# A change to a kernel

A Trainium2 kernel in raw Bass. Each change is traced through the code before it is run; then its result is given, and at the end why.

## The inputs

From the reference program:

~~~python
kernel_name = 'mk_gnn_preln_d4_gnn_r8_c3aec7'
~~~

The reference program's inputs, by name, type and shape:

~~~text
x: float32 [1250, 512]
src: int32 [20000]
dst: int32 [20000]
edge_type_2: int32 [20000]
node_vec1: float32 [1250, 1]
L0_gnn_f_w1: float32 [64, 16]
L0_gnn_f_b1: float32 [16]
L0_gnn_f_w2: float32 [16, 16]
L0_gnn_f_b2: float32 [16]
L0_gnn_s1_w: float32 [4, 16, 512]
L0_gnn_s1_b: float32 [4, 512]
L0_gnn_b1_w: float32 [4, 16, 512]
L0_gnn_b1_b: float32 [4, 512]
L0_gnn_wq: float32 [4, 512, 512]
L0_gnn_bq: float32 [4, 512]
L0_gnn_wk: float32 [4, 512, 512]
L0_gnn_bk: float32 [4, 512]
L0_gnn_wv: float32 [4, 512, 512]
L0_gnn_bv: float32 [4, 512]
L0_gnn_wo: float32 [4, 512, 512]
L0_gnn_bo: float32 [4, 512]
L0_gnn_s2_w: float32 [4, 16, 512]
L0_gnn_s2_b: float32 [4, 512]
L0_gnn_b2_w: float32 [4, 16, 512]
L0_gnn_b2_b: float32 [4, 512]
L0_gnn_m_w1: float32 [4, 512, 512]
L0_gnn_m_b1: float32 [4, 512]
L0_gnn_m_w2: float32 [4, 512, 512]
L0_gnn_m_b2: float32 [4, 512]
L1_gnn_wc: float32 [512, 512]
L1_gnn_wn: float32 [512, 512]
L1_gnn_bias: float32 [512]
L2_gnn_basis1: float32 [30, 512, 512]
L2_gnn_att1: float32 [2, 30]
L2_gnn_gate_w1: float32 [2, 512, 1]
L2_gnn_root1: float32 [512, 512]
L2_gnn_bias1: float32 [512]
L2_gnn_basis2: float32 [30, 512, 512]
L2_gnn_att2: float32 [2, 30]
L2_gnn_gate_w2: float32 [2, 512, 1]
L2_gnn_root2: float32 [512, 512]
L2_gnn_bias2: float32 [512]
L3_gnn_label: int32 [1]
L3_gnn_W1_l: float32 [512, 512]
L3_gnn_W1_r: float32 [512, 512]
L3_gnn_b1: float32 [512]
L3_gnn_W2_l: float32 [512, 512]
L3_gnn_W2_r: float32 [512, 512]
L3_gnn_b2: float32 [512]
~~~

## The kernel

This version passes the check below. Parts that the changes do not touch are left out, as marked.

~~~python
from contextlib import ExitStack
import numpy as np
import concourse.bass as bass
from concourse import mybir
F32, F32R, F16, BF16 = mybir.dt.float32, mybir.dt.float32r, mybir.dt.float16, mybir.dt.bfloat16
I32 = mybir.dt.int32
ALU, ACT, AX = mybir.AluOpType, mybir.ActivationFunctionType, mybir.AxisListType
N, D, E = 1250, 512, 20000
P = 125
T = N // P
KD = D // 128
HEADS, BLOCKS, BASES = 4, 4, 30
DH = D // HEADS
COND, FREQS = 16, 32
EC = E // P
BUCKETS = 2 * T
RUNS = 4
PLACE = T * N + 12
GROUP, STEPS = 512, 4
GROUPS = (E + BUCKETS * (GROUP - 1)) // GROUP
SLOTS = GROUPS * STEPS
QUARTER = 314
HALF = 2 * QUARTER
HALVES = (0, N - HALF)
COLS = ((0, 418), (418, 416), (834, 416))
WIDE = ((0, 512), (512, 512), (1024, 226))
EPS = 1e-5
BIG = 1.0e30
PREP = (10, 20, 30)
COND_AT = (40, 43, 46)
class Job:
    def __init__(self, slot, full, reuse, emptied):
        self.slot, self.full, self.reuse, self.emptied = slot, full, reuse, emptied
class Walk:
    def __init__(self):
        self.n, self.i, self.per = 0, None, 0
    def enter(self, i, per):
        self.i, self.per = i, per
    def leave(self):
        self.n, self.i = self.n + (BLOCKS - 1) * self.per, None
    def take(self):
        n, self.n = self.n, self.n + 1
        if self.i is None:
            return Job(n % 2, n + 1, n // 2 or None, n // 2 + 1)
        a, b = self.i * self.per, self.i * (self.per // 2)
        return Job(n % 2, a + (n + 1), b + n // 2, b + (n // 2 + 1))
def at(i, per, k):
    return k if i is None else i * per + k
def plan_block(w):
    g = {"proj": {}, "mrow": {}, "den": {}, "out": {}}
    def project(h):
        if h < HEADS:
            g["proj"][h] = [w.take() for _ in range(6)]
    def max_row(h):
        if h < HEADS:
            g["mrow"][h] = [w.take() for _ in range(3)]
    project(0)
    g["v"] = [w.take() for _ in range(T)]
    project(1)
    max_row(0)
    for h in range(HEADS):
        project(h + 2)
        max_row(h + 1)
        g["den"][h] = w.take()
        g["out"][h] = [w.take() for _ in range(T)]
    g["up"] = [w.take() for _ in range(3 * KD)]
    g["down"] = [w.take() for _ in range(T)]
    return g
_w = Walk()
plan_block(_w)
LIN_PER_BLOCK = _w.n
def plan_post(w):
    g = {}
    def tiles(*names):
        for name in names:
            g[name] = [w.take() for _ in range(T)]
    def woven(*names):
        for name in names:
            g[name] = []
        for _ in range(T):
            for name in names:
                g[name].append(w.take())
# ... lines 83 to 95 left out
    woven(("mean3", 1), ("self3", 1))
    return g
class Score:
    def __init__(self, n, kind, h, j, before):
        self.n, self.slot, self.kind, self.h, self.j, self.before = n, n % 2, kind, h, j, before
def plan_scores():
    out, last = [], [None, None]
    def add(kind, h, j):
        s = Score(len(out), kind, h, j, last[len(out) % 2])
        last[s.slot] = s
        out.append(s)
    for j in range(2 * T):
        add("max", 0, j)
    for h in range(HEADS):
        for j in range(2 * T):
            add("exp", h, j)
            if h + 1 < HEADS:
                add("max", h + 1, j)
    return out
SCORES = {(s.kind, s.h, s.j): s for s in plan_scores()}
SCORES_PER_BLOCK = len(SCORES)
EXPS = MAXES = HEADS * 2 * T
def build(nc, a, out):
    stack = ExitStack()
    with stack:
        def sem(name):
            return stack.enter_context(nc.semaphore(name))
        def sb_in(ctx):
            return lambda name, shape, dt: ctx.enter_context(nc.sbuf_tensor(name, shape, dt))
        sb = sb_in(stack)
        ct2_d = nc.dram_tensor("ct2_d", (N, N), F16, kind="Internal").ap()
        crow_d = nc.dram_tensor("crow_d", (N, N), F16, kind="Internal").ap()
        x = sb("x", [P, T, D], F32)
        yT = sb("yT", [128, KD, N], F32)
        big = sb("big", [128, T * D], F32)
        vrow = big[0:P, :].rearrange("p (t d) -> p t d", d=D)
        hidT = big[:, 0:KD * N].rearrange("p (k n) -> p k n", n=N)
        w = [sb(f"w{s}", [128, KD, D], F32) for s in range(3)]
        ident = sb("ident", [128, 128], F32)
# ... lines 135 to 144 left out
        ps = stack.enter_context(nc.psum_tensor("ps", [128, 8 * 512], F32))
        def in_banks(p, c0):
            return ps[0:p, c0:c0 + 1024].rearrange("p (b n) -> p b n", n=512)[:, :, 0:QUARTER]
        def in_quarters(rows):
            return rows.rearrange("p (b n) -> p b n", n=QUARTER)
        def lin_ps(job, parts, n, c0=0):
            return ps[0:parts, 3072 + 512 * job.slot + c0:3072 + 512 * job.slot + c0 + n]
        def score_ps(slot):
            return in_banks(P, slot * 1024)
        o_ps = ps[:, 2048:3072]
        o_halves = in_banks(128, 2048)
        def scale_ps(t):
            return ps[0:P, (t % 2) * 1024:(t % 2) * 1024 + D]
        def turn_ps(t):
            return ps[:, (t % 2) * 1024 + 512:(t % 2) * 1024 + 1024].rearrange("p (k n) -> p k n", k=KD)
        lin_full = sem("lin_full")
        lin_empty = [sem(f"lin_empty{s}") for s in range(2)]
        consts_set = sem("consts_set")
        edges_in = sem("edges_in")
        payload_ready = sem("payload_ready")
        ecount_ready = sem("ecount_ready")
        tri_done = sem("tri_done")
        slot_hot_ready = sem("slot_hot_ready")
        row_hot_ready = sem("row_hot_ready")
        edge_placed = sem("edge_placed")
        carry_ready = sem("carry_ready")
        onehot_ready = sem("onehot_ready")
        onehot_used = sem("onehot_used")
        group_full = sem("group_full")
        run_ready = sem("run_ready")
        bucket_placed = sem("bucket_placed")
        ct2_out = [sem(f"ct2_out{t}") for t in range(T // 2)]
        ct_ready = sem("ct_ready")
        crow_ps_full = sem("crow_ps_full")
        crow_copied = sem("crow_copied")
        mneg_ready = sem("mneg_ready")
        crow_out = [sem(f"crow_out{s}") for s in range(4)]
        pre_in = sem("pre_in")
        phase_ready = sem("phase_ready")
        emb_ready = sem("emb_ready")
        silu_ready = sem("silu_ready")
        zexp_ready = sem("zexp_ready")
        var_ready = sem("var_ready")
        rstd_ready = sem("rstd_ready")
        norm_ready = sem("norm_ready")
        xn_ready = sem("xn_ready")
        x0_ready = sem("x0_ready")
        scale_full = sem("scale_full")
        stage_in = sem("stage_in")
        cw_ready = sem("cw_ready")
        cond_hi = sem("cond_hi")
        scaled_ready = sem("scaled_ready")
        turn_full = sem("turn_full")
        turned_ready = sem("turned_ready")
        blk_done = sem("blk_done")
        blkc_in = sem("blkc_in")
        w_in = [sem(f"w_in{s}") for s in range(3)]
        hi_ready = sem("hi_ready")
        score_full = sem("score_full")
        exp_done = sem("exp_done")
        max_done = sem("max_done")
        neg_max_ready = sem("neg_max_ready")
        prob_ready = sem("prob_ready")
        pv_done = sem("pv_done")
        psum_done = sem("psum_done")
        o_copied = sem("o_copied")
        xbias_done = sem("xbias_done")
        out_done = sem("out_done")
        sums_read = sem("sums_read")
        keep = ExitStack()
        sk = sb_in(keep)
        typed = sk("typed", [P, PLACE], I32)
        def per_node_rows(dt, half):
            return typed[:, half * (PLACE // 2):(half + 1) * (PLACE // 2)].bitcast(dt)[:, 0:T * N].rearrange("p (t n) -> p t n", n=N)
        ct, typed1, mneg = per_node_rows(F16, 0), per_node_rows(F16, 1), per_node_rows(BF16, 1)
        condS = sk("condS", [128, N + 2], F32R)
        fw1 = sk("fw1", [2 * FREQS, COND], F32)
        fw2 = sk("fw2", [COND, 128], F32)
        fb1 = sk("fb1", [COND, 1], F32)
        fb2 = sk("fb2", [128, 1], F32)
        freq = sk("freq", [2 * FREQS, 1], F32)
        quarter = sk("quarter", [2 * FREQS, 1], F32)
        noise = yT[0:2 * FREQS, 0, :]
        turns = yT[0:2 * FREQS, 1, :]
        whole = yT[0:2 * FREQS, 2, :]
        emb = yT[0:2 * FREQS, 3, :]
        z = hidT[0:COND, 0, :]
        zexp = hidT[0:COND, 1, :]
        silu = hidT[0:COND, 2, :]
        adj = ExitStack()
        sa = sb_in(adj)
        onehot_src = sa("onehot_src", [128, 4, N], F16)
        onehot_dst = sa("onehot_dst", [128, 2, STEPS, P], F16)
        col_iota = sa("col_iota", [128, N], F16)
        run = sa("run", [P, RUNS, N], F16)
        row_hot = sa("row_hot", [P, 4, 128], F16)
        slot_hot = sa("slot_hot", [P, 4, 2, SLOTS], F16)
        carry = sa("carry", [P, 2, P], F16)
        crow = sa("crow", [P, 4, N], F16)
        ident16 = sa("ident16", [P, P], F16)
        esrc = sa("esrc", [P, EC], I32)
        edst = sa("edst", [P, EC], I32)
        etyp = sa("etyp", [P, EC], I32)
        key = sa("key", [P, EC], F32)
        thr = sa("thr", [P, BUCKETS + 1], F32)
        ge = yT[0:P, :, :].rearrange("p k n -> p (k n)")[:, 0:(BUCKETS + 1) * EC].rearrange("p (b c) -> p b c", c=EC)
        oh = sa("oh", [P, BUCKETS, EC], F32)[:]
        incl = big[0:P, 0:BUCKETS * EC].rearrange("p (b c) -> p b c", c=EC)
        zero = sa("zero", [128, 1], F32)
        bsum = sa("bsum", [P, EC], F32)
        src1 = sa("src1", [P, EC], F32)
        dst1 = sa("dst1", [P, EC], F32)
        cnt = sa("cnt", [P, BUCKETS], F32)
        tri = sa("tri", [P, P], F32)
        ones_sq = sa("ones_sq", [P, 128], F32)
        toti = sa("toti", [128, BUCKETS], I32)
        ngr = sa("ngr", [128, BUCKETS], F32)
        egr = sa("egr", [128, BUCKETS], F32)
        base = sa("base", [P, BUCKETS], F32)
        base2 = sa("base2", [P, BUCKETS], F32)
        pos = sa("pos", [P, EC], F32)
        posi = sa("posi", [P, EC], I32)
        ia = sa("ia", [P, EC], I32)
# ... lines 268 to 301 left out
        so = sb_in(post)
        so("ct_place", [P, PLACE], F16)
        pieces = so("pieces", [P, 2, T, D], F32R)
        counts_r = so("counts_r", [P, 2, T, P], F32R)
        ct2 = so("ct2", [P, T, N], F16)
        agg = so("agg", [P, T, D], F32)
        ring = [so(f"basis{s}", [128, D], F32) for s in range(3)]
        py = so("py", [P, 2, D], F32)
        att_w = big[:, KD * N:KD * N + 4 * BASES].rearrange("p (a r b) -> p a r b", a=2, r=2)
        gate_w = so("gate_w", [128, 2, KD, 2], F32)
        gate = so("gate", [P, T, 2], F32)
        per_node = stats[:].rearrange("p t s -> p (t s)")[:, 0:T]
        ones_h = so("ones_h", [P, 1], F16)
        post.close()
        mixed = [[big[:, r * KD * D:(r + 1) * KD * D].rearrange("p (k n) -> p k n", n=D) for r in range(2)],
                 [w[0], w[1]]]
        post_in = sem("post_in")
# ... lines 319 to 329 left out
        rows3_in = sem("rows3_in")
        att_in = sem("att_in")
        gate_exp = sem("gate_exp")
        gate_ready = sem("gate_ready")
        mixed_ready = sem("mixed_ready")
        agg_ready = sem("agg_ready")
        pbias_done = sem("pbias_done")
        tile_ready = sem("tile_ready")
        block = stack.enter_context(nc.Block())
        @block.sync
        def _(sp):
            for dst_, name in ((esrc, "src"), (edst, "dst"), (etyp, "edge_type_2")):
                sp.dma_start(dst_[:], a[name].rearrange("(p c) -> p c", c=EC)).then_inc(edges_in, 16)
            sp.dma_start(x[:], a["x"].rearrange("(t p) d -> p t d", p=P)).then_inc(pre_in, 16)
            for dst_, name in ((fw1, "L0_gnn_f_w1"), (fw2, "fw2_stack"), (fb1, "f_b1"), (fb2, "fb2_stack")):
                sp.dma_start(dst_[:], a[name]).then_inc(pre_in, 16)
            for s, name in ((0, "wv"), (1, "wq"), (2, "wk")):
                sp.dma_start(w[s][:], a[name][0].rearrange("(k p) n -> p k n", p=128)).then_inc(w_in[s], 16)
            sp.wait_ge(payload_ready, 1)
            sp.dma_start(noise, a["node_vec1"].partition_broadcast(2 * FREQS)).then_inc(phase_ready, 16)
            sp.wait_ge(bucket_placed, GROUPS)
            for t in range(0, T, 2):
                sp.dma_start(ct2_d[t * P:(t + 2) * P, :].rearrange("(t p) n -> p t n", p=P),
                             typed1[:, t:t + 2, :]).then_inc(ct2_out[t // 2], 16)
            walk = Walk()
            walk.n = 8
            sp.wait_ge(blk_done, 1)
            sp.dma_start(stage, a["cw1"][0]).then_inc(stage_in, 16)
            with sp.Fori(0, BLOCKS) as i:
                walk.enter(i, LIN_PER_BLOCK)
                g = plan_block(walk)
                sp.wait_ge(blk_done, at(i, 1, 1))
                sp.dma_start(brow[:], a["brow"][i].partition_broadcast(P)).then_inc(blkc_in, 16)
                sp.wait_ge(cw_ready, at(i, 2, 1))
                sp.dma_start(stage, a["cw2"][i]).then_inc(stage_in, 16)
                sp.dma_start(bcol[:].rearrange("p k c -> p (k c)"), a["bcol"][i]).then_inc(blkc_in, 16)
                def load(s, name, j):
                    sp.dma_start(w[s][:], a[name][j].rearrange("(k p) n -> p k n", p=128)).then_inc(w_in[s], 16)
                sp.wait_ge(lin_full, g["v"][-1].full)
                load(0, "wo", i)
                sp.wait_ge(lin_full, g["proj"][HEADS - 1][-1].full)
                load(1, "m_w1", i)
                load(2, "m_w2", i)
                sp.wait_ge(lin_full, g["out"][HEADS - 1][-1].full)
                load(0, "wv", i + 1)
                sp.wait_ge(cw_ready, at(i, 2, 2))
                sp.dma_start(stage, a["cw1"][i + 1]).then_inc(stage_in, 16)
                sp.wait_ge(lin_full, g["up"][-1].full)
                load(1, "wq", i + 1)
# ... lines 379 to 382 left out
            sp.wait_ge(cw_ready, 2 * BLOCKS + 1)
            sp.dma_start(big[0:P, :].rearrange("p (t d) -> p t d", d=D),
                         a["x"].rearrange("(t p) d -> p t d", p=P)).then_inc(post_in, 16)
            sp.dma_start(gate_w[:].rearrange("p a k r -> p (a k r)"), a["gate_w"]).then_inc(post_in, 16)
            sp.dma_start(brow[:], a["post_rows"][0:3, :].partition_broadcast(P)).then_inc(post_in, 16)
            sp.wait_ge(norm_ready, 10)
            sp.dma_start(big[:, KD * N:KD * N + 4 * BASES], a["att"].partition_broadcast(128)).then_inc(att_in, 16)
            for n in range(2 * BASES * KD):
                layer, b, k = n // (KD * BASES), n // KD % BASES, n % KD
# ... lines 392 to 402 left out
        def _(pool):
            def drained_inc(s):
                nc.gpsimd.drain().then_inc(s, 1)
# ... lines 406 to 436 left out
            for c in range(EC):
                if c >= 4:
                    pool.wait_ge(edge_placed, c - 3)
                nc.gpsimd.tensor_scalar(row_hot[:, c % 4, :], col_iota[0:P, 0:128], slot_row[:, c:c + 1], None,
                                        ALU.is_equal).then_inc(row_hot_ready, 1)
            nc.gpsimd.drain()
            for g in range(GROUPS):
# ... lines 444 to 452 left out
            def stack_matrices(ln, loads):
                pool.wait_ge(stage_in, loads)
                mine = cw[:, 2 * ln:2 * ln + 2, :]
                nc.gpsimd.tensor_tensor(mine, stage, zcol[:].unsqueeze(1).to_broadcast([128, 2, D]), ALU.add)
                nc.gpsimd.drain()
                for rows in (slice(32, 64), slice(96, 128)):
                    nc.gpsimd.tensor_tensor(mine[rows], stage[rows], mine[rows].bitcast(F32), ALU.subtract)
                    nc.gpsimd.drain()
# ... lines 461 to 501 left out
            def norm_power(count):
                pool.wait_ge(var_ready, count)
                nc.gpsimd.tensor_tensor(rstd[:], var[:], mhalf[:], ALU.pow).then_inc(rstd_ready, 1)
            def add_bias(rows, row, read):
                pool.wait_ge(row_ready, read)
                nc.gpsimd.tensor_tensor(x[:], x[:], rows[:, row:row + 1, :].to_broadcast([P, T, D]),
                                        ALU.add).then_inc(pbias_done, 1)
            def late_load(dst_, src_, job, signal):
                pool.wait_ge(lin_full, job.full)
                nc.gpsimd.dma_start(dst_, src_).then_inc(signal, 16)
            def matrix(name):
                return a[name].rearrange("(k p) n -> p k n", p=128)
            def count_rows(d):
                return d.rearrange("(t p) n -> p t n", p=P)
# ... lines 516 to 534 left out
        def _(dve):
            V = nc.vector
            def statistics(count, summed=False):
# ... lines 538 to 547 left out
                V.scalar_tensor_tensor(out=nmr[:], in0=mv[:, :, 0], scalar=-1.0, in1=rstd[:],
                                       op0=ALU.mult, op1=ALU.mult).then_inc(norm_ready, 1)
            walk = Walk()
            jb, jt = walk.take(), walk.take()
# ... lines 552 to 567 left out
            V.scalar_tensor_tensor(out=dst1[:], in0=bsum[:], scalar=-float(P), in1=key[:],
                                   op0=ALU.mult, op1=ALU.add)
            V.drain().then_inc(ecount_ready, 1)
            V.tensor_scalar(dst1[:], dst1[:], 1.0, None, ALU.add)
# ... lines 572 to 584 left out
            V.scalar_tensor_tensor(out=base[:], in0=base2[:], scalar=float(GROUP), in1=base[:],
                                   op0=ALU.mult, op1=ALU.add)
            V.drain()
            V.tensor_tensor(base[:, 1:], base[:, 1:], incl[:, 0:BUCKETS - 1, EC - 1], ALU.subtract)
            V.drain()
            V.tensor_tensor(incl, incl, base[:].unsqueeze(2).to_broadcast([P, BUCKETS, EC]), ALU.add)
            V.drain()
            V.tensor_tensor(incl, incl, oh, ALU.mult)
            V.drain()
            V.tensor_reduce(pos[:], incl.rearrange("p b c -> p c b"), AX.X, ALU.add)
# ... lines 595 to 606 left out
            for c in range(EC):
                if c >= 4:
                    dve.wait_ge(edge_placed, c - 3)
                V.tensor_scalar(slot_hot[:, c % 4, 0, :], col_iota[0:P, 0:SLOTS], slot_col[:, c:c + 1], src1[:, c:c + 1],
                                ALU.is_equal, ALU.mult)
                V.tensor_scalar(slot_hot[:, c % 4, 1, :], col_iota[0:P, 0:SLOTS], slot_col[:, c:c + 1], dst1[:, c:c + 1],
                                ALU.is_equal, ALU.mult).then_inc(slot_hot_ready, 1)
            V.tensor_tensor(gcmp[:], egr[:].unsqueeze(1).to_broadcast([128, GROUPS + 1, BUCKETS]),
                            gi[:].unsqueeze(2).to_broadcast([128, GROUPS + 1, BUCKETS]), ALU.is_le)
# ... lines 616 to 619 left out
            V.drain()
            V.tensor_tensor(same[:], bk[:, 0:GROUPS], bk[:, 1:GROUPS + 1], ALU.is_equal)
            V.tensor_scalar(placef[:], bk[:, 0:GROUPS], float(T), float((PLACE - T * N) // 2), ALU.is_ge, ALU.mult)
            V.drain()
            V.scalar_tensor_tensor(out=placef[:], in0=bk[:, 0:GROUPS], scalar=float(N // 2), in1=placef[:],
                                   op0=ALU.mult, op1=ALU.add)
            V.drain()
            V.tensor_copy(placei[:], placef[:])
            def first_norm():
                dve.wait_ge(pre_in, 80)
                statistics(1)
                dve.wait_ge(phase_ready, 16)
                V.tensor_scalar(turns, noise, freq[:], 1.0 / 16.0, ALU.mult, ALU.mult)
                V.drain()
                V.tensor_scalar(turns, turns, quarter[:], None, ALU.add)
                V.drain()
                V.tensor_scalar(whole, turns, 12582912.0, -12582912.0, ALU.add, ALU.add)
                V.drain()
                V.tensor_tensor(turns, turns, whole, ALU.subtract)
                V.drain().then_inc(emb_ready, 1)
            def finish_silu():
                dve.wait_ge(zexp_ready, 1)
                V.tensor_scalar(zexp, zexp, 1.0, None, ALU.add)
                V.drain()
                V.reciprocal(zexp, zexp)
                V.drain()
                V.tensor_tensor(silu, z, zexp, ALU.mult)
                V.drain().then_inc(silu_ready, 1)
            for _ in range(3):
                walk.take()
            cj = [walk.take() for _ in range(3)]
            def cond_low(n):
                (c0, nn), job = COLS[n], cj[n]
                dve.wait_ge(cond_hi, n + 1)
                V.scalar_tensor_tensor(out=condS[64:128, c0:c0 + nn],
                                       in0=ps[64:128, 3072 + 512 * job.slot:3072 + 512 * job.slot + nn],
                                       scalar=fb2[64:128, :], in1=condS[64:128, c0:c0 + nn].bitcast(F32),
                                       op0=ALU.add, op1=ALU.subtract).then_inc(lin_empty[job.slot], 1)
            dve.wait_ge(edge_placed, EC)
            V.tensor_copy(es[:].rearrange("p a s -> p (a s)"), o_ps[:, 0:2 * SLOTS])
            V.drain()
            for g in range(GROUPS):
                if g >= 2:
                    dve.wait_ge(onehot_used, STEPS * (g - 1))
                V.tensor_tensor(onehot_dst[:, g % 2, :, :], col_iota[:, 0:P].unsqueeze(1).to_broadcast([128, STEPS, P]),
                                es[:, 1, g * STEPS:(g + 1) * STEPS].unsqueeze(2).to_broadcast([128, STEPS, P]), ALU.is_equal)
                for j in range(STEPS):
                    n = g * STEPS + j
                    if n >= 4:
                        dve.wait_ge(onehot_used, n - 3)
                    V.tensor_scalar(onehot_src[:, n % 4, :], col_iota[:], es[:, 0, n:n + 1], None, ALU.is_equal).then_inc(onehot_ready, 1)
                if g == PREP[0]:
                    first_norm()
                if g == PREP[2]:
                    finish_silu()
                if g - 2 in COND_AT:
                    cond_low(COND_AT.index(g - 2))
            dve.wait_ge(bucket_placed, GROUPS)
            for t in range(T):
                V.tensor_tensor(ct[:, t, :], ct[:, t, :], typed1[:, t, :], ALU.add).then_inc(ct_ready, 1)
            for s in range(T):
                dve.wait_ge(crow_copied, s + 1)
                if s % 2 == 0:
                    dve.wait_ge(ct2_out[s // 2], 16)
                V.tensor_scalar(mneg[:, s, :], crow[:, s % 4, :], 0.0, -BIG, ALU.is_equal, ALU.mult).then_inc(mneg_ready, 1)
            dve.wait_ge(x0_ready, T)
            for s in range(4):
                dve.wait_ge(crow_out[s], 16 * ((T + 3 - s) // 4))
            V.memset(ones_r[:].bitcast(F32), 1.0)
            V.memset(mrow[:].bitcast(F32), 0.0)
            V.memset(condS[:, N:N + 2].bitcast(F32), 0.0)
            V.memset(ident_r[:].bitcast(F32), 0.0)
            V.drain()
            V.tensor_copy(ident_r[:, 0:P], ident[0:P, 0:P])
            for t in range(T):
                V.bn_stats(stats[:, t, :], x[:, t, :])
            V.drain().then_inc(blk_done, 1)
            with dve.Fori(0, BLOCKS) as i:
                walk.enter(i, LIN_PER_BLOCK)
                g = plan_block(walk)
                def scale_rows(ln):
                    for t in range(T):
                        n = ln * T + t
                        dve.wait_ge(scale_full, at(i, 2 * T, n + 1))
                        dve.wait_ge(xn_ready, at(i, 2 * T, n + 1))
                        if t >= 2:
                            dve.wait_ge(turn_full, at(i, 2 * T, n - 1))
                        V.scalar_tensor_tensor(out=y[:, t % 2, :], in0=scale_ps(t), scalar=1.0, in1=xn[:, t % 2, :],
                                               op0=ALU.add, op1=ALU.mult).then_inc(scaled_ready, 1)
                statistics(at(i, 2, 2), True)
                scale_rows(0)
                def low_parts(h):
                    for n, job in enumerate(g["proj"][h]):
                        which, (c0, nn) = n // 3, COLS[n % 3]
                        dve.wait_ge(hi_ready, at(i, 6 * HEADS, 6 * h + n + 1))
                        V.scalar_tensor_tensor(out=qk_lo[:, h % 2, which, c0:c0 + nn], in0=lin_ps(job, 128, nn),
                                               scalar=bcol[:, which, h:h + 1],
                                               in1=qk_hi[:, h % 2, which, c0:c0 + nn].bitcast(F32),
                                               op0=ALU.add, op1=ALU.subtract).then_inc(lin_empty[job.slot], 1)
                def masked_max(h, j):
                    s = SCORES["max", h, j]
                    t, c0 = j // 2, HALVES[j % 2]
                    dve.wait_ge(score_full, at(i, SCORES_PER_BLOCK, s.n + 1))
                    V.tensor_tensor(tick[:, MAXES // HEADS * h + j:MAXES // HEADS * h + j + 1], zcol[0:1, :], zcol[0:1, :], ALU.add)
                    V.tensor_tensor_reduce(out=score_ps(s.slot), in0=score_ps(s.slot), in1=in_quarters(mneg[:, t, c0:c0 + HALF]),
                                           scale=1.0, scalar=-BIG, op0=ALU.add, op1=ALU.max,
                                           accum_out=mxp[:, t, j % 2:j % 2 + 1]).then_inc(max_done, 1)
                def negate_max(h):
                    V.drain()
                    V.tensor_tensor(mx[:], mxp[:, :, 0], mxp[:, :, 1], ALU.max)
                    V.drain()
                    V.tensor_scalar(nmx[:], mx[:], -1.0, None, ALU.mult)
                    V.drain().then_inc(neg_max_ready, 1)
                low_parts(0)
# ... lines 734 to 741 left out
                for h in range(HEADS):
                    for j in range(2 * T):
# ... lines 744 to 747 left out
                        dve.wait_ge(exp_done, at(i, EXPS, n + 1))
                        V.scalar_tensor_tensor(out=prob[:, n % 3, 0:nn], in0=prob[:, n % 3, 0:nn], scalar=BIG,
                                               in1=ct[:, t, c0:c0 + nn], op0=ALU.min, op1=ALU.mult).then_inc(prob_ready, 1)
                    if h + 1 < HEADS:
                        negate_max(h + 1)
# ... lines 753 to 762 left out
                    for t, job in enumerate(g["out"][h]):
                        dve.wait_ge(lin_full, job.full)
                        V.scalar_tensor_tensor(out=x[:, t, :], in0=lin_ps(job, P, D), scalar=rden[:, t:t + 1],
                                               in1=x[:, t, :], op0=ALU.mult, op1=ALU.add).then_inc(lin_empty[job.slot], 1)
                        if h == HEADS - 1:
                            V.drain()
# ... lines 769 to 781 left out
            def mix(n):
                for _ in range(2 * n):
# ... lines 784 to 787 left out
                    for r in range(2):
                        acc = mixed[layer][r][:, k, :]
                        scale = att_w[:, layer, r, b:b + 1]
                        if b == 0:
                            V.tensor_scalar(acc, ring[u % 3][:], scale, None, ALU.mult)
                        else:
                            V.scalar_tensor_tensor(out=acc, in0=ring[u % 3][:], scalar=scale, in1=acc,
                                                   op0=ALU.mult, op1=ALU.add)
                    V.drain().then_inc(basis_used, 1)
                    if u % (KD * BASES) == KD * BASES - 1:
                        V.drain().then_inc(mixed_ready, 1)
            split = [0]
            def split_rows(jobs, scale, extra):
                for t, job in enumerate(jobs):
                    split[0] += 1
                    dve.wait_ge(first_piece, split[0])
                    if scale is None:
                        V.tensor_tensor(pieces[:, 1, t, :], lin_ps(job, P, D), pieces[:, 0, t, :].bitcast(F32),
                                        ALU.subtract).then_inc(lin_empty[job.slot], 1)
                    else:
                        V.scalar_tensor_tensor(out=pieces[:, 1, t, :], in0=lin_ps(job, P, D), scalar=scale(t),
                                               in1=pieces[:, 0, t, :].bitcast(F32), op0=ALU.mult,
                                               op1=ALU.subtract).then_inc(lin_empty[job.slot], 1)
                    V.drain().then_inc(pieces_ready, 1)
                    mix(extra)
            def add_to(rows, t, job, scale=None):
                dve.wait_ge(lin_full, job.full)
                if scale is None:
                    return V.tensor_tensor(rows[:, t, :], rows[:, t, :], lin_ps(job, P, D), ALU.add)
                return V.scalar_tensor_tensor(out=rows[:, t, :], in0=lin_ps(job, P, D), scalar=scale, in1=rows[:, t, :],
                                              op0=ALU.mult, op1=ALU.add)
            dve.wait_ge(post_in, 48)
            V.tensor_tensor(x[:], x[:], big[0:P, :].rearrange("p (t d) -> p t d", d=D), ALU.add)
            statistics(10)
            dve.wait_ge(att_in, 16)
# ... lines 823 to 838 left out
            def gates(layer):
                dve.wait_ge(gate_exp, layer + 1)
                V.tensor_scalar(gate[:], gate[:], 1.0, None, ALU.add)
                V.drain()
                V.reciprocal(gate[:], gate[:])
                V.drain().then_inc(gate_ready, 1)
            gates(0)
            for r in range(2):
                split_rows(g["msg", 0, r], lambda t: gate[:, t, r:r + 1], 1)
                for t, job in enumerate(g["agg", 0, r]):
                    if r == 0:
                        dve.wait_ge(lin_full, job.full)
                        V.tensor_tensor(agg[:, t, :], lin_ps(job, P, D), brow[:, 1, :], ALU.add).then_inc(lin_empty[job.slot], 1)
                    else:
                        add_to(agg, t, job).then_inc(lin_empty[job.slot], 1)
                        V.drain().then_inc(agg_ready, 1)
# ... lines 855 to 871 left out
            for t in range(T):
                job = g["mean3", 0][t]
                dve.wait_ge(lin_full, job.full)
                V.scalar_tensor_tensor(out=agg[:, t, :], in0=lin_ps(job, P, D), scalar=per_node[:, t:t + 1],
                                       in1=brow[:, 0, :], op0=ALU.mult, op1=ALU.add).then_inc(lin_empty[job.slot], 1)
                V.drain()
                job = g["self3", 0][t]
# ... lines 879 to 890 left out
        def _(act):
            A = nc.scalar
# ... lines 893 to 896 left out
            for g in range(GROUPS):
                act.wait_ge(*((group_full, g) if g else (onehot_used, STEPS)))
                if g >= RUNS:
                    act.wait_ge(bucket_placed, g - RUNS + 1)
                A.activation(run[:, g % RUNS, :], ps[0:P, (g % 2) * 1536:(g % 2) * 1536 + N], ACT.Copy).then_inc(run_ready, 1)
                if g + 1 < GROUPS:
                    A.activation(carry[:, (g + 1) % 2, :], ident16[:], ACT.Copy, scale=same[0:P, g:g + 1]).then_inc(carry_ready, 1)
                if g == PREP[0]:
                    act.wait_ge(norm_ready, 1)
                    for t in range(T):
                        A.activation(x[:, t, :], x[:, t, :], ACT.Relu, bias=nmr[:, t:t + 1], scale=rstd[:, t:t + 1]).then_inc(x0_ready, 1)
                    act.wait_ge(emb_ready, 1)
                    A.activation(emb, turns, ACT.Sin, scale=6.2831850)
                    A.drain().then_inc(emb_ready, 1)
                if g == PREP[1]:
                    for (c0, nn), job in zip(COLS, hj):
                        act.wait_ge(lin_full, job.full)
                        A.activation(z[:, c0:c0 + nn], lin_ps(job, COND, nn), ACT.Identity, bias=fb1[:]).then_inc(lin_empty[job.slot], 1)
                    A.drain()
                    A.activation(zexp, z, ACT.Exp, scale=-1.0).then_inc(zexp_ready, 1)
                if g in COND_AT:
                    (c0, nn), job = COLS[COND_AT.index(g)], cj[COND_AT.index(g)]
                    act.wait_ge(lin_full, job.full)
                    A.activation(condS[:, c0:c0 + nn], lin_ps(job, 128, nn), ACT.Identity, bias=fb2[:]).then_inc(cond_hi, 1)
            for s in range(T):
                act.wait_ge(crow_ps_full, s + 1)
                if s >= 4:
                    act.wait_ge(crow_out[s % 4], 16 * (s // 4))
                    act.wait_ge(mneg_ready, s - 3)
                src_ps = ps[0:P, (s % 2) * 1024:(s % 2) * 1024 + 1024].bitcast(F16)
                for t0, nt in ((0, 8), (8, T - 8)):
                    A.activation(crow[:, s % 4, t0 * P:(t0 + nt) * P].rearrange("p (t n) -> p t n", n=P),
                                 src_ps[:, t0 * 128:t0 * 128 + nt * (P + 1)].rearrange("p (t n) -> p t n", n=P + 1)[:, :, 0:P],
                                 ACT.Copy)
                A.drain().then_inc(crow_copied, 1)
                act.wait_ge(crow_copied, s + 1)
                act.dma_start(crow_d[s * P:(s + 1) * P, :], crow[:, s % 4, :]).then_inc(crow_out[s % 4], 16)
            with act.Fori(0, BLOCKS) as i:
                walk.enter(i, LIN_PER_BLOCK)
                g = plan_block(walk)
                def norm(ln, count):
                    act.wait_ge(norm_ready, count)
                    for t in range(T + 1):
                        if t < T:
                            if t >= 2:
                                act.wait_ge(scaled_ready, at(i, 2 * T, ln * T + t - 1))
                            A.activation(xn[:, t % 2, :], x[:, t, :], ACT.Identity, bias=nmr[:, t:t + 1],
                                         scale=rstd[:, t:t + 1]).then_inc(xn_ready, 1)
                        if t:
                            act.wait_ge(turn_full, at(i, 2 * T, ln * T + t))
                            A.activation(yT[:, :, (t - 1) * P:t * P], turn_ps(t - 1)[:, :, 0:P], ACT.Copy).then_inc(turned_ready, 1)
                norm(0, at(i, 2, 2))
                act.wait_ge(blkc_in, at(i, 32, 32))
                def high_parts(h):
                    for n, job in enumerate(g["proj"][h]):
                        which, (c0, nn) = n // 3, COLS[n % 3]
                        act.wait_ge(lin_full, job.full)
                        A.activation(qk_hi[:, h % 2, which, c0:c0 + nn], lin_ps(job, 128, nn), ACT.Identity,
                                     bias=bcol[:, which, h:h + 1]).then_inc(hi_ready, 1)
                def max_row(h):
                    for n, job in enumerate(g["mrow"][h]):
                        t0, t1 = 4 * n, min(4 * n + 4, T)
                        act.wait_ge(lin_full, job.full)
                        A.activation(mrow[0:1, t0 * P:t1 * P].rearrange("o (t n) -> o t n", n=P),
                                     lin_ps(job, 1, (t1 - t0) * (P + 1)).rearrange("o (t n) -> o t n", n=P + 1)[:, :, 0:P],
                                     ACT.Copy).then_inc(lin_empty[job.slot], 1)
                def copy_o(h, half):
                    act.wait_ge(pv_done, at(i, EXPS, h * 2 * T + (half + 1) * T))
                    if h == 0 and half == 0:
                        act.wait_ge(cw_ready, at(i, 2, 2))
                    if half:
                        act.wait_ge(o_copied, at(i, 2 * HEADS, 2 * h + 1))
                    A.activation(in_quarters(oT[:, HALVES[half]:HALVES[half] + HALF]), o_halves, ACT.Copy).then_inc(o_copied, 1)
                high_parts(0)
                high_parts(1)
# ... lines 972 to 996 left out
            def turned(jobs, src_, func, to, ready=None, first=None, scaled=True):
                for t in range(T + 1):
                    if t < T:
# ... lines 1000 to 1003 left out
                        if scaled:
                            A.activation(py[:, t % 2, :], src_[:, t, :], func, bias=nmr[:, t:t + 1],
                                         scale=rstd[:, t:t + 1]).then_inc(row_ready, 1)
                        else:
                            A.activation(py[:, t % 2, :], src_[:, t, :], func).then_inc(row_ready, 1)
                    if t:
                        job = jobs[t - 1]
                        act.wait_ge(lin_full, job.full)
                        A.activation(to[:, :, (t - 1) * P:t * P],
                                     lin_ps(job, 128, KD * P).rearrange("p (k n) -> p k n", k=KD),
                                     ACT.Copy).then_inc(lin_empty[job.slot], 1)
            converted = []
            def convert_counts(counts, gathers, tiles):
                for t in tiles:
                    n = len(converted)
                    if n >= 2:
                        act.wait_ge(lin_full, converted[n - 2].full)
                    A.activation(counts_r[:, n % 2, :, :], counts[:, :, t * P:(t + 1) * P], ACT.Copy).then_inc(counts_ready, 1)
                    converted.append(gathers[t])
            def high_parts_and_counts(jobs, counts, gathers, scale=None):
                convert_counts(counts, gathers, range(2))
                for t, job in enumerate(jobs):
                    act.wait_ge(lin_full, job.full)
                    A.activation(pieces[:, 0, t, :], lin_ps(job, P, D), ACT.Copy,
                                 scale=1.0 if scale is None else scale(t)).then_inc(first_piece, 1)
                convert_counts(counts, gathers, range(2, T))
            def gate_logits(layer):
                job = g["gate", layer]
                act.wait_ge(lin_full, job.full)
                A.activation(gate[:].rearrange("p t r -> p (t r)"), lin_ps(job, P, 2 * T), ACT.Exp,
                             scale=-1.0).then_inc(lin_empty[job.slot], 1)
                A.drain().then_inc(gate_exp, 1)
                act.wait_ge(gate_ready, layer + 1)
            act.wait_ge(norm_ready, 10)
            turned(g["norm1"], x, ACT.Relu, yT)
            high_parts_and_counts(g["beta1"], ct, g["mean1"])
            act.wait_ge(norm_ready, 11)
            turned(g["norm2"], x, ACT.Relu, yT)
            gate_logits(0)
            act.wait_ge(ct0_ready, 1)
# ... lines 1044 to 1049 left out
            act.wait_ge(norm_ready, 12)
            turned(g["norm3"], x, ACT.Relu, yT)
            act.wait_ge(ctr_in, 16)
            high_parts_and_counts(g["sage", 0], ct, g["mean3", 0])
# ... lines 1054 to 1056 left out
        def _(pe):
            mm = nc.tensor.matmul
            walk = Walk()
            def reuse(job):
                if job.reuse is not None:
                    pe.wait_ge(lin_empty[job.slot], job.reuse)
# ... lines 1063 to 1074 left out
            for g in range(GROUPS):
                if g >= 2:
                    pe.wait_ge(run_ready, g - 1)
                for j in range(STEPS):
                    n = g * STEPS + j
                    pe.wait_ge(onehot_ready, n + 1)
                    for c0, nn in WIDE:
                        last = mm(ps[0:P, (g % 2) * 1536 + c0:(g % 2) * 1536 + c0 + nn], onehot_dst[:, g % 2, j, :],
                                  onehot_src[:, n % 4, c0:c0 + nn], start=(j == 0), stop=(g == 0 and j == STEPS - 1))
                    last.then_inc(onehot_used, 1)
                if g:
                    pe.wait_ge(carry_ready, g)
                    pe.wait_ge(run_ready, g)
                    for c0, nn in WIDE:
                        last = mm(ps[0:P, (g % 2) * 1536 + c0:(g % 2) * 1536 + c0 + nn], carry[:, g % 2, :],
                                  run[:, (g - 1) % RUNS, c0:c0 + nn], start=False, stop=True)
                    last.then_inc(group_full, 1)
                if g == PREP[1]:
                    pe.wait_ge(pre_in, 80)
                    pe.wait_ge(emb_ready, 2)
                    for (c0, nn), job in zip(COLS, hj):
                        reuse(job)
                        mm(lin_ps(job, COND, nn), fw1[:], emb[:, c0:c0 + nn], start=True, stop=True).then_inc(lin_full, 1)
                if g in COND_AT:
                    pe.wait_ge(silu_ready, 1)
                    (c0, nn), job = COLS[COND_AT.index(g)], cj[COND_AT.index(g)]
                    reuse(job)
                    mm(lin_ps(job, 128, nn), fw2[:], silu[:, c0:c0 + nn], start=True, stop=True).then_inc(lin_full, 1)
            pe.wait_ge(run_ready, GROUPS)
            for s in range(T):
                if s >= 2:
                    pe.wait_ge(crow_copied, s - 1)
                dst_ps = ps[0:P, (s % 2) * 1024:(s % 2) * 1024 + 1024].bitcast(F16)
                for t in range(T):
                    if s == 0:
                        pe.wait_ge(ct_ready, t + 1)
                    c0 = t * (P + 1) if t < 8 else 1024 + (t - 8) * (P + 1)
                    last = nc.tensor.transpose(dst_ps[:, c0:c0 + P], ct[:, t, s * P:(s + 1) * P], ident16[:])
                last.then_inc(crow_ps_full, 1)
            pe.wait_ge(crow_copied, T)
            def row_product(job, lhs, t, weight):
                reuse(job)
                for k in range(KD):
                    last = mm(lin_ps(job, P, D), lhs[:, k, t * P:(t + 1) * P], weight[:, k, :],
                              start=(k == 0), stop=(k == KD - 1))
                last.then_inc(lin_full, 1)
            def col_product(job, lhs, chunk, weight, m):
                c0, nn = COLS[chunk]
                reuse(job)
                for k in range(KD):
                    last = mm(lin_ps(job, 128, nn), weight[:, k, m * 128:(m + 1) * 128], lhs[:, k, c0:c0 + nn],
                              start=(k == 0), stop=(k == KD - 1))
                last.then_inc(lin_full, 1)
            with pe.Fori(0, BLOCKS) as i:
                walk.enter(i, LIN_PER_BLOCK)
                g = plan_block(walk)
                pe.wait_ge(cw_ready, at(i, 2, 1))
                def affine(ln):
                    for t in range(T + 1):
                        if t < T:
                            mm(scale_ps(t), condS[:, t * P:(t + 1) * P], cw[:, 2 * ln, :],
                               start=True, stop=True).then_inc(scale_full, 1)
                        if t:
                            n = ln * T + t
                            pe.wait_ge(scaled_ready, at(i, 2 * T, n))
# ... lines 1140 to 1152 left out
                def project(h):
                    for n, job in enumerate(g["proj"][h]):
                        col_product(job, yT, n % 3, w[1 + n // 3], h)
                def projected(h):
                    for job in g["proj"][h][-2:]:
                        pe.wait_ge(lin_empty[job.slot], job.emptied)
                def slot_free(s):
                    if s.before is not None:
                        b = s.before
                        if b.kind == "max":
                            pe.wait_ge(max_done, at(i, MAXES, b.h * 2 * T + b.j + 1))
                        else:
                            pe.wait_ge(exp_done, at(i, EXPS, b.h * 2 * T + b.j + 1))
                def max_scores(h, j):
                    s = SCORES["max", h, j]
                    t = j // 2
                    slot_free(s)
                    for b in range(2):
                        c0 = HALVES[j % 2] + b * QUARTER
                        last = mm(score_ps(s.slot)[:, b, :], qk_hi[:, h % 2, 0, t * P:(t + 1) * P],
                                  qk_hi[:, h % 2, 1, c0:c0 + QUARTER], start=True, stop=True)
                    last.then_inc(score_full, 1)
# ... lines 1175 to 1189 left out
                def weighted_values(h, j):
                    n, t = h * 2 * T + j, j % T
                    pe.wait_ge(prob_ready, at(i, EXPS, n + 1))
                    if t == 0 and n >= T:
                        pe.wait_ge(o_copied, at(i, 2 * HEADS, n // T))
                    for b in range(2):
                        last = mm(o_halves[:, b, :], vrow[:, t, h * DH:(h + 1) * DH],
                                  prob[:, n % 3, b * QUARTER:(b + 1) * QUARTER],
                                  start=(t == 0), stop=(t == T - 1))
                    last.then_inc(pv_done, 1)
                def max_row(h):
                    pe.wait_ge(neg_max_ready, at(i, HEADS, h + 1))
                    for n, job in enumerate(g["mrow"][h]):
                        reuse(job)
                        tiles = range(4 * n, min(4 * n + 4, T))
                        for t in tiles:
                            last = mm(lin_ps(job, 1, P + 1, (t - 4 * n) * (P + 1)), nmx[:, t:t + 1], ident_r[:],
                                      start=True, stop=True)
                        last.then_inc(lin_full, 1)
                    for job in g["mrow"][h][-2:]:
                        pe.wait_ge(lin_empty[job.slot], job.emptied)
                project(0)
                pe.wait_ge(w_in[0], at(i, 32, 16))
                for t, job in enumerate(g["v"]):
                    row_product(job, yT, t, w[0])
                    if t == 0:
                        projected(0)
# ... lines 1217 to 1263 left out
            def turn(jobs):
                for t, job in enumerate(jobs):
                    reuse(job)
                    rows_turned[0] += 1
                    pe.wait_ge(row_ready, rows_turned[0])
                    for k in range(KD):
                        last = nc.tensor.transpose(lin_ps(job, 128, P, k * P), py[:, t % 2, k * 128:(k + 1) * 128],
                                                   ident[0:P, 0:P])
                    last.then_inc(lin_full, 1)
                for job in jobs[-2:]:
                    pe.wait_ge(lin_empty[job.slot], job.emptied)
# ... lines 1275 to 1291 left out
            def edge_counts(job, mats):
                reuse(job)
                for t in range(T):
                    for k in range(T):
                        last = mm(lin_ps(job, P, 1, t), mats[:, k, t * P:(t + 1) * P], ones_h[:], start=(k == 0), stop=(k == T - 1))
                last.then_inc(lin_full, 1)
# ... lines 1298 to 1343 left out
def kernel(**inputs):
# ... lines 1345 to 1384 left out
    aps = {k: nc.dram_tensor("in_" + k, v.shape, mybir.dt.from_np(v.dtype), kind="ExternalInput").ap()
           for k, v in arrays.items()}
    out = nc.dram_tensor("out", (N, D), F32, kind="ExternalOutput").ap()
# ... lines 1388 to 1390 left out
~~~

## The check

Each version is built for the chip and then run in the instruction-level simulator with its race detector on. The run must end, and the outputs must be finite and agree with the reference within bounds. A version can fail by a data race, a semaphore race, a deadlock, NaN or inf, wrong values, a read of memory that it has not written, or a refusal by the build. The simulator fills memory that was never written with NaN and refuses most reads of bytes that still belong to an earlier tile.

## Change 1, to the kernel above

~~~diff
--- before.py
+++ after.py
@@ -178,7 +178,7 @@
         crow_ps_full = sem("crow_ps_full")
         crow_copied = sem("crow_copied")
         mneg_ready = sem("mneg_ready")
-        crow_out = [sem(f"crow_out{s}") for s in range(4)]
+        crow_out = [sem(f"crow_out{s}") for s in range(2)]
         pre_in = sem("pre_in")
         phase_ready = sem("phase_ready")
         emb_ready = sem("emb_ready")
@@ -211,6 +211,9 @@
         xbias_done = sem("xbias_done")
         out_done = sem("out_done")
         sums_read = sem("sums_read")
+        def turned_counts(s):
+            home, n = (yT.rearrange("p k n -> p (k n)"), s) if s < 2 else (big, s - 2)
+            return home[0:P, :].bitcast(F16)[:, n * N:(n + 1) * N]
         keep = ExitStack()
         sk = sb_in(keep)
         typed = sk("typed", [P, PLACE], I32)
@@ -240,7 +243,6 @@
         row_hot = sa("row_hot", [P, 4, 128], F16)
         slot_hot = sa("slot_hot", [P, 4, 2, SLOTS], F16)
         carry = sa("carry", [P, 2, P], F16)
-        crow = sa("crow", [P, 4, N], F16)
         ident16 = sa("ident16", [P, P], F16)
         esrc = sa("esrc", [P, EC], I32)
         edst = sa("edst", [P, EC], I32)
@@ -351,6 +353,9 @@
             for t in range(0, T, 2):
                 sp.dma_start(ct2_d[t * P:(t + 2) * P, :].rearrange("(t p) n -> p t n", p=P),
                              typed1[:, t:t + 2, :]).then_inc(ct2_out[t // 2], 16)
+            for s in range(T):
+                sp.wait_ge(crow_copied, s + 1)
+                sp.dma_start(crow_d[s * P:(s + 1) * P, :], turned_counts(s)).then_inc(crow_out[0 if s < 2 else 1], 16)
             walk = Walk()
             walk.n = 8
             sp.wait_ge(blk_done, 1)
@@ -678,13 +683,17 @@
             for t in range(T):
                 V.tensor_tensor(ct[:, t, :], ct[:, t, :], typed1[:, t, :], ALU.add).then_inc(ct_ready, 1)
             for s in range(T):
-                dve.wait_ge(crow_copied, s + 1)
+                dve.wait_ge(crow_ps_full, s + 1)
                 if s % 2 == 0:
                     dve.wait_ge(ct2_out[s // 2], 16)
-                V.tensor_scalar(mneg[:, s, :], crow[:, s % 4, :], 0.0, -BIG, ALU.is_equal, ALU.mult).then_inc(mneg_ready, 1)
+                src_ps = ps[0:P, (s % 2) * 1024:(s % 2) * 1024 + 1024].bitcast(F16)
+                for t0, nt in ((0, 8), (8, T - 8)):
+                    last = V.tensor_scalar(mneg[:, s, t0 * P:(t0 + nt) * P].rearrange("p (t n) -> p t n", n=P),
+                                           src_ps[:, t0 * 128:t0 * 128 + nt * (P + 1)].rearrange("p (t n) -> p t n", n=P + 1)[:, :, 0:P],
+                                           0.0, -BIG, ALU.is_equal, ALU.mult)
+                last.then_inc(mneg_ready, 1)
             dve.wait_ge(x0_ready, T)
-            for s in range(4):
-                dve.wait_ge(crow_out[s], 16 * ((T + 3 - s) // 4))
+            dve.wait_ge(crow_out[1], 16 * (T - 2))
             V.memset(ones_r[:].bitcast(F32), 1.0)
             V.memset(mrow[:].bitcast(F32), 0.0)
             V.memset(condS[:, N:N + 2].bitcast(F32), 0.0)
@@ -920,17 +929,13 @@
                     A.activation(condS[:, c0:c0 + nn], lin_ps(job, 128, nn), ACT.Identity, bias=fb2[:]).then_inc(cond_hi, 1)
             for s in range(T):
                 act.wait_ge(crow_ps_full, s + 1)
-                if s >= 4:
-                    act.wait_ge(crow_out[s % 4], 16 * (s // 4))
-                    act.wait_ge(mneg_ready, s - 3)
                 src_ps = ps[0:P, (s % 2) * 1024:(s % 2) * 1024 + 1024].bitcast(F16)
                 for t0, nt in ((0, 8), (8, T - 8)):
-                    A.activation(crow[:, s % 4, t0 * P:(t0 + nt) * P].rearrange("p (t n) -> p t n", n=P),
-                                 src_ps[:, t0 * 128:t0 * 128 + nt * (P + 1)].rearrange("p (t n) -> p t n", n=P + 1)[:, :, 0:P],
-                                 ACT.Copy)
-                A.drain().then_inc(crow_copied, 1)
-                act.wait_ge(crow_copied, s + 1)
-                act.dma_start(crow_d[s * P:(s + 1) * P, :], crow[:, s % 4, :]).then_inc(crow_out[s % 4], 16)
+                    last = A.activation(turned_counts(s)[:, t0 * P:(t0 + nt) * P].rearrange("p (t n) -> p t n", n=P),
+                                        src_ps[:, t0 * 128:t0 * 128 + nt * (P + 1)].rearrange("p (t n) -> p t n", n=P + 1)[:, :, 0:P],
+                                        ACT.Copy)
+                last.then_inc(crow_copied, 1)
+            act.wait_ge(crow_out[0], 32)
             with act.Fori(0, BLOCKS) as i:
                 walk.enter(i, LIN_PER_BLOCK)
                 g = plan_block(walk)
@@ -1104,6 +1109,7 @@
             for s in range(T):
                 if s >= 2:
                     pe.wait_ge(crow_copied, s - 1)
+                    pe.wait_ge(mneg_ready, s - 1)
                 dst_ps = ps[0:P, (s % 2) * 1024:(s % 2) * 1024 + 1024].bitcast(F16)
                 for t in range(T):
                     if s == 0:
@@ -1112,6 +1118,7 @@
                     last = nc.tensor.transpose(dst_ps[:, c0:c0 + P], ct[:, t, s * P:(s + 1) * P], ident16[:])
                 last.then_inc(crow_ps_full, 1)
             pe.wait_ge(crow_copied, T)
+            pe.wait_ge(mneg_ready, T)
             def row_product(job, lhs, t, weight):
                 reuse(job)
                 for k in range(KD):
~~~

### Trace

1. Hunks in order.
   - `crow_out` goes from 4 semaphores to 2.
   - `turned_counts(s)` is new. It is an F16 row block of N in `yT` (s < 2) or `big` (s ≥ 2).
   - The SBUF tensor `crow` is deleted.
   - SP gains T waits on `crow_copied` and T stores to `crow_d`, which increment `crow_out[0]` or `crow_out[1]`.
   - DVE's mask loop waits `crow_ps_full` and reads PSUM in two pieces, incrementing `mneg_ready` on the second. Its final wait becomes `crow_out[1]` at 16*(T-2).
   - ACT's loop writes `turned_counts(s)`, increments `crow_copied` on the second activation, and loses its slot waits, drain and DMA. It then waits `crow_out[0]` at 32.
   - PE gains `mneg_ready` waits at s-1 in the loop and at T after it.

2. Bounds of the new home. T = 10, N = 1250, P = 125. `yT` flat is 4*1250 = 5000 F32, which is 10000 F16 per partition. s = 0 takes 0:1250 and s = 1 takes 1250:2500, so both lie in F32 columns 0:1250, which is k = 0. `big` has 5120 F32, or 10240 F16. s = 2 takes 0:1250 and s = 9 takes n = 7, 8750:10000. All are inside, and no two blocks share bytes.

3. Who else holds those bytes? k = 0 of `yT` is `noise`, read by DVE in `first_norm()` at g = 10. `ge` also covers it, and DVE's uses come earlier. `z`, `zexp` and `silu` are rows of `hidT`, which is `big`. The last reader is PE's `mm(... fw2[:], silu ...)` at g = 46. ACT writes only after `crow_ps_full`, whose transposes come later on PE, and the Trainium skill's TensorE page says matmuls complete in program order. The transposes also wait `ct_ready`, which DVE increments after all its group work. `incl` is earlier DVE work too. These reuses are ordered.

4. Are the stored rows fully written? Each ACT row is 8*125 = 1000 columns plus 2*125 = 250, so 1250. The sources are `t*126` for t < 8 and 1024 + (t-8)*126, exactly PE's `c0`. In F16 units the second piece starts at 8*128 = 1024, which is F32 column 512, the second bank. No unwritten gap is read, because `[:, :, 0:P]` drops column 125. The `crow_copied` increment sits on the second activation. ACT is strict FIFO and the increment fires when that instruction completes, so it covers the first piece as well. SP then waits `crow_copied, s + 1`. The removed drain loses nothing the DMA needs.

5. Semaphore counts. `crow_out[0]` receives two increments of 16 and ACT waits 32. `crow_out[1]` receives eight and DVE waits 16*8 = 128. Both waits need every increment on their semaphore, so no partial sum of different DMAs can meet them. `ct2_out` is unchanged. `mneg_ready` rises by one per s on DVE and reaches 10. `crow_copied` likewise reaches 10.

6. Could the new waits form a cycle? s = 0 and s = 1: PE waits for neither count. s = 2: PE needs `crow_copied` 1 and `mneg_ready` 1. DVE's s = 0 needs `crow_ps_full` 1 and `ct2_out[0]`, whose DMA SP issued before its new loop. s = 5: PE needs both counts at 4, given by s = 3. s = 9: PE needs 8 and 8, given by s = 7. ACT waits no slot. DVE's 128 needs `crow_copied` 10, which ACT reaches without DVE's final wait. SP reaches `blk_done` after ten stores. No cycle appears.

7. Overwrite of the next block's data. `vrow` is `big`. DVE passes `crow_out[1]` before `blk_done`, and before `statistics` supplies the `norm_ready` value that ACT's `norm(0, ...)` needs. ACT's first `yT` write comes after `crow_out[0]` 32. The writers of `vrow` are left out, but their products depend on `yT` from that norm. Deleting `crow` frees 10000 bytes and shifts later `sa` tensors. `ident16`, last read by the transposes, is finished before DVE passes `crow_ps_full` 10, so DVE's memsets of `ones_r` and `mrow` stay ordered behind it. Allocations after that are partly left out. No growth occurs.

8. `mneg[:, s]` overlays `typed1[:, s]`, both two bytes wide. The reader by DMA is `ct2_out[s // 2]`, waited for at each even s. At s = 1 the wait for index 0 has already covered rows 0 and 1. DVE's own additions from `typed1` all precede this loop. The write is closed against the DMA by `dve.wait_ge(ct2_out[s // 2], 16)`, and against the additions by the wait for `crow_ps_full`, whose transposes wait `ct_ready`.

9. Is DVE's new operand legal? It is one F16 input in PSUM with an SBUF output in BF16. VectorE may read PSUM at any dtype with element alignment, and the output is not in PSUM, so the 4-byte write rule does not apply. The shapes are [125, 8, 125] and [125, 2, 125] on both sides.

10. Who touches the PSUM banks, and when? For s = 0, `src_ps` is F32 columns 0:1024, banks 0 and 1. ACT waits `act.wait_ge(crow_ps_full, s + 1)` and reads piece 0 from bank 0, then piece 1 from bank 1. DVE waits `dve.wait_ge(crow_ps_full, s + 1)` and reads the same pieces in the same order, from the same partitions 0:125. Both are released by one increment. Before the change DVE waited `crow_copied` and read SBUF, so it touched none of these banks here.

11. Does anything order the two reads? ACT does not wait `mneg_ready` anywhere in the loop any more, and DVE does not wait `crow_copied`. DVE's extra wait at even s is for a DMA store, which ACT does not depend on. s = 1: banks 2 and 3, with no extra wait on DVE. s = 5: PE issued the transposes after `crow_copied` 4 and `mneg_ready` 4, so both readers may be idle when `crow_ps_full` becomes 6. s = 9 is the same. PE's two waits order its writes against both readers, but not the readers against each other.

12. Is read against read harmless? The bytes are not modified, so on plain memory it would be. The Trainium skill's PSUM page says otherwise: any two different engines on one bank and quadrant at once raise `PSUM_COLLISION`, ScalarE-read with VectorE-read included, and colliding readers mostly get wrong data. Other places in this kernel where both engines read one linear bank have an order, such as `dve.wait_ge(cond_hi, n + 1)`, `dve.wait_ge(hi_ready, ...)` and `dve.wait_ge(first_piece, split[0])`. Here no such line exists, so this is an unordered bank conflict at the first turned tile or soon after.

13. Ranking. Bounds, reuse of `yT` and `big`, semaphore totals and the wait graph close. The one open fault is the pair of ACT and DVE reads of `src_ps`, released together for each s. Whether the check counts two reads as a conflict is the remaining uncertainty. By the bank rule, the forecast is a PSUM bank conflict reported as a data race. Without that rule the values would come out right.

Verdict before the run: it fails with a data race (chance of passing: 45 in 100).

### Result

The version failed with a data race.

~~~text
PsumBankConflict: PSUM bank conflict (core 0): DVE READ(ps) and the earlier Activation READ(ps) both use PSUM bank 0, partitions 0-31, and nothing orders them: the earlier instruction is Activation instruction #136 and engine DVE is only synchronized with Activation instructions through #135.
Prior Instruction I-6829 : ACT Activation wait:S[crow_ps_full]>=1 out=[dt.float16@yT_set:[[10000, 125], [1, 1000]]] in=[dt.float16@ps_set:[[8192, 125], [126, 8], [1, 125]], 0, 1, 0] func=ActivationFunctionType.Copy 
Current Instruction I-3655 : DVE TensorScalarPtr wait:S[ct2_out0]>=16 out=[dt.bfloat16@typed_set+12512:[[25024, 125], [1, 1000]]] in=[dt.float16@ps_set:[[8192, 125], [126, 8], [1, 125]], 0, -1000000000000000000000000000000] op0=AluOpType.is_equal reverse0=False op1=AluOpType.mult reverse1=False apply_transpose=False is_tensor_scalar_addr=False is_scalar_tensor_tensor=False is_tensor_tensor_scan=False negate_second_output=False 
~~~

## Trying a fix

Steps 10 to 12 found it: Activation's `ACT.Copy` (#136) and DVE's `TensorScalarPtr` meet in bank 0, partitions 0-31, at s = 0, and DVE knows Activation only through #135. DVE must wait for `crow_copied`, already counted per tile; ACT needs no new wait.

~~~diff
--- before.py
+++ after.py
@@ -684,5 +684,5 @@
                 V.tensor_tensor(ct[:, t, :], ct[:, t, :], typed1[:, t, :], ALU.add).then_inc(ct_ready, 1)
             for s in range(T):
-                dve.wait_ge(crow_ps_full, s + 1)
+                dve.wait_ge(crow_copied, s + 1)
                 if s % 2 == 0:
                     dve.wait_ge(ct2_out[s // 2], 16)
~~~

`crow_copied` at s + 1 puts both ACT reads of a tile before DVE's, and implies `crow_ps_full` at s + 1. ACT's tile s + 1 uses the other two banks; tile s + 2 waits through PE for `mneg_ready` s + 1. ACT's loop waits only for PE, and PE's tile s + 2 waits only for the counts that tile s gives, so no cycle arises. The remaining risk is a hidden conflict over the reused `yT` and `big` bytes, whose left-out users cannot be checked. Chance of passing: 86 in 100.

The patched version passed the check.

The run confirms the forecast: the one changed wait suffices, and no hidden fault over `yT` or `big` appeared; the patched version was not run on a chip. It cures the fault and keeps DVE's direct PSUM read and the deletion of `crow`. The "must" above is too strong: by the printed waits, ACT waiting for `mneg_ready` at s + 1 before it reads a tile would order the two readers as well, though that was not run. It gives up the overlap of the two reads of one tile, also across the tile's two different banks. PE's `crow_copied` waits are now implied by its `mneg_ready` waits.

## Why change 1 failed

The deciding rule is in the message and in the Trainium skill's PSUM page: two engines on one bank and quadrant at once collide, ScalarE read with VectorE read included. By that page, where the two reads overlap in time on one bank and quadrant, a chip can raise `PSUM_COLLISION`, and the colliding reads mostly return wrong data. The fault is therefore not only one of the check.

The trace in hindsight. The forecast was right. Steps 10 to 12 decided it, and they hold. The recount agrees: ten stores split 2 and 8, waits at 32 and 128, `crow` 4*1250*2 = 10000 bytes per partition, PE's waits at 4 for s = 5 and 8 for s = 9. Step 7 leaned partly on left-out lines, `statistics` and the writers of `vrow`, and said so only for the latter. The result settles the doubt in step 13: the checker does count two reads of one bank as a conflict. The patched version passed, so the check found no second fault behind the first.

To carry over. When two different engines use one PSUM bank and quadrant, check that something orders every pair of their accesses, whichever columns they touch: the TensorE writer with each reader, and the ScalarE and VectorE readers with each other. Read against read on one bank and quadrant is a conflict; different banks, or different quadrants of one bank, are not.
